# A change to a kernel

A Trainium2 kernel in raw Bass. Each change is traced through the code before it is run; then its result is given, and at the end why.

## The inputs

From the reference program:

~~~python
kernel_name = 'mk_prb_d1_jaxref_r4_40ec00'
~~~

The reference program's inputs, by name, type and shape:

~~~text
L0_attn_x: float32 [4, 512, 512]
L0_attn_wq: float32 [512, 512]
L0_attn_wk: float32 [512, 256]
L0_attn_wv: float32 [512, 256]
L0_attn_wo: float32 [512, 512]
L0_ffn_W_up: float32 [2048, 512]
L0_ffn_W_gate: float32 [2048, 512]
L0_ffn_W_down: float32 [512, 2048]
~~~

## The kernel

This version passes the check below. Parts that the changes do not touch are left out, as marked.

~~~python
import concourse.bass as bass
from concourse import mybir
from contextlib import ExitStack
import numpy as np
F32 = mybir.dt.float32
F16 = mybir.dt.float16
U32 = mybir.dt.uint32
ALU = mybir.AluOpType
ACT = mybir.ActivationFunctionType
AX = mybir.AxisListType
RMAX = bass.bass_isa.ReduceOp.max
RADD = bass.bass_isa.ReduceOp.add
P = 128
B, S, D = 4, 512, 512
H, KV, HD = 16, 8, 32
HA = H + KV
E = 2048
C = D // P
T = S // P
ET = E // P
STK = 3 * HD
ROWS = STK + 2
EPS = 1e-5
X_UP = 11
W_UP = 14
MAX_DOWN = 9
H_DOWN = 4
MAX_GROUPS = H * T // 2
def build(nc, x, wq, wk, wv, wo, w_up_t, w_gate_t, w_down_t, rope_c, rope_s, ident_in, out):
    ctx = ExitStack()
    with ctx:
        def sb(name, shape, dt):
            return ctx.enter_context(nc.sbuf_tensor(name, shape, dt))
        def sem(name):
            return ctx.enter_context(nc.semaphore(name))
        def as16(ap):
            return ap.bitcast(F16)
        x_v = x.rearrange("b (t p) d -> b p t d", p=P)
        out_v = out.rearrange("b (t p) d -> b p t d", p=P)
        t_up = sb("t_up", [P, C, E], F16)
        t_gate = sb("t_gate", [P, C, E], F16)
        w_qkv = sb("w_qkv", [P, 2, C, 1024], F16)
        w_o = sb("w_o", [P, 2, C, D], F16)
        ident = sb("identity", [P, P], F16)
# ... lines 45 to 48 left out
        x_in = sb("x_in", [P, T, D], F32)
        late = sb("late", [P, 8192], F32)
        t_down = as16(late[:, 0:4096]).rearrange("p (e d) -> p e d", e=ET)
        a_tok = as16(late[:, 4096:6144]).rearrange("p (s t d) -> p s t d", s=2, t=T)
        y = late[:, 6144:8192].rearrange("p (t d) -> p t d", t=T)
        hid_raw = sb("hid_raw", [P, 8192], F32)
        hid = as16(hid_raw[:, :]).rearrange("p (s e n) -> p s e n", s=2, e=ET)
# ... lines 56 to 62 stand in the diff
        rope_a = p32[:, 0, 0:HA * HD].rearrange("p (h d) -> p h d", d=HD)
        rope_b = p32[:, 1, 0:HA * HD].rearrange("p (h d) -> p h d", d=HD)
        xs32 = ph[:, 0, :, :].rearrange("p a b -> p (a b)").bitcast(F32).rearrange(
            "p (n d) -> p n d", n=2)
        x_tok = ph[:, 1, :, :].rearrange("p a (s d) -> p (a s) d", s=1).rearrange(
# ... lines 68 to 80 stand in the diff
        rden = sb("rden", [P, T, 1], F32)
        mx = sb("mx", [P, T, H], F32)
        m_tok = sb("m_tok", [P, T, 2, H], F16)
        m_row = sb("m_row", [2 * H, S], F16)
# ... lines 85 to 91 stand in the diff
        theta = sb("theta", [P, 3], F32)
        ntheta = sb("ntheta", [P, 3], F32)
        wmax = sb("wmax", [P, 4], F32)
        wmax_all = sb("wmax_all", [P, 4], F32)
        wpow = sb("wpow", [P, 4], F32)
        winv = sb("winv", [P, 4], F32)
# ... lines 98 to 100 left out
        minus_half = sb("minus_half", [P, T], F32)
        SC, TANH, CD, CA = (coef[:, n:n + 1] for n in (0, 1, 2, 3))
# ... lines 103 to 108 stand in the diff
            absmax_done absmax_all winv_done whi_done wlo_done
            sum_part sum_done sum_all theta_done neg_done up_t gate_t down_t coef_done setup
# ... lines 111 to 118 left out
        (const_in, wq_in, wk_in, wv_in, wo_in, x_in_s, y_in, y_out,
# ... lines 120 to 126 left out
         up_ready, gate_ready, tanh_done, t1_done, h32_ready, hid_done,
         rden_done, e_done, ef_done, attn_done,
# ... lines 129 to 134 stand in the diff
            with eng.Fori(1, H // 2) as i:
                pair(b, i)
        def ge(eng, s, value):
            if not isinstance(value, int) or value > 0:
                eng.wait_ge(s, value)
        @block.sync
        def _(sp):
            sp.dma_start(x_in[:], x_v[0]).then_inc(x_in_s, 16)
            for w, s_in, lo, n in ((wq, wq_in, 0, 512), (wk, wk_in, 512, 256), (wv, wv_in, 768, 256)):
                sp.dma_start(w_raw[:, :, lo:lo + n], w.rearrange("(c p) n -> p c n", p=P)).then_inc(s_in, 16)
# ... lines 145 to 155 stand in the diff
            for c in range(C):
                sp.dma_start(hid_v[:, c * 4:c * 4 + 4, :], down_v[:, c * 4:c * 4 + 4, :]).then_inc(down_in[c], 16)
            def rows_of_maxima(b):
                sp.wait_ge(m_row_s, b + 1)
                for part_ in range(2):
                    sp.dma_start(stk[STK + part_:STK + part_ + 1, 0:H, :],
# ... lines 162 to 172 stand in the diff
                    sp.dma_start(out_v[b - 1, :, t, :], y[:, t, :]).then_inc(y_out, 16)
            sp.wait_ge(y_out, (B - 1) * T * 16)
            sp.dma_start(y, x_v[B - 1]).then_inc(y_in, 16)
# ... lines 176 to 179 left out
        def layernorm_rstd(pool, b=0):
            pool.wait_ge(eps_done, b + 1)
            nc.gpsimd.tensor_tensor(rstd[:, 1, :], rstd[:, 0, :], minus_half[:], ALU.pow).then_inc(pow_done, 1)
        def layernorm_lo(pool, b):
            for t in range(T):
# ... lines 185 to 197 stand in the diff
                                    ALU.mult).then_inc(hid_done, 1)
            pool.wait_ge(hid_done, 2 * n + 1)
            nc.gpsimd.tensor_tensor(hid[:, 1, e, :], h32[:, j, :], hid[:, 0, e, :],
                                    ALU.subtract).then_inc(hid_done, 1)
        def attn_pool(pool, n, j, h):
            pool.wait_ge(ef_done, n + 1)
            nc.gpsimd.tensor_tensor(norm_a[:], norm_e[:, j], norm_f[:, j], ALU.add)
            hi = a_tok[:, 0, :, bass.ts(h, HD)]
            lo = a_tok[:, 1, :, bass.ts(h, HD)]
# ... lines 207 to 209 left out
        def pair_pool(b, i):
            pool = nc.gpsimd
            n = (b * (H // 2) + i) * 2
            if isinstance(i, int) and i == 0:
                ge(pool, aT_ready, b * T)
# ... lines 215 to 220 stand in the diff
            attn_pool(pool, b * H + H - 1, 1, H - 1)
        @block.gpsimd
        def _(pool):
            nc.gpsimd.memset(one[:], 1.0).then_inc(setup, 1)
# ... lines 225 to 242 stand in the diff
                last_head_pool(pool, b)
        def weight_parts():
            return [(w_raw[:, :, lo:lo + n], (w_qkv[:, 0, :, lo:lo + n], w_qkv[:, 1, :, lo:lo + n]))
                    for lo, n in ((0, 512), (512, 256), (768, 256))] + [
                        (wo_raw, (w_o[:, 0], w_o[:, 1]))]
        def attn_t_act(act, b, t):
            act.wait_ge(aT_ready, (b - 1) * T + t + 1)
            if t == 0:
# ... lines 251 to 267 stand in the diff
            hi_part(2)
            xn_out(1)
# ... lines 270 to 281 stand in the diff
                for g in range(3):
                    k = 3 * t + g
                    act.wait_ge(qkT_ready, b * 3 * T + k + 1)
# ... lines 285 to 290 stand in the diff
        def head_act(act, n, j):
            for half in range(2):
                act.wait_ge(sc_ready, 2 * n + half + 1)
                scores = psum[:, 2 * half:2 * half + 2, :]
                ge(act, pl_ready, 2 * n + half - 1)
                nc.scalar.activation(p32[:, half, :], scores, ACT.Exp, scale=SC).then_inc(p32_ready, 1)
                if half == 0:
# ... lines 298 to 306 stand in the diff
            if isinstance(i, int) and isinstance(b, int):
                act.wait_ge(coef_done, 1)
            head_act(act, n, 0)
# ... lines 310 to 319 stand in the diff
                all_pairs(act, b, pair_act)
            for t in range(T):
                attn_t_act(act, B, t)
        def layernorm_stats(dve, b):
            dve.wait_ge(x_in_s, 16 * (b + 1))
            for t in range(T):
                nc.vector.bn_stats(stats[:, t, :], x_in[:, t, :]).then_inc(mv_done, 1)
            dve.wait_ge(mv_done, b * (2 * T) + T)
            nc.vector.memset(spare[:], 0.0)
            for t in range(T):
# ... lines 330 to 336 stand in the diff
            dve.wait_ge(newton, 3 * b + 1)
            nc.vector.tensor_tensor(c, a, v, ALU.mult).then_inc(newton, 1)
            dve.wait_ge(newton, 3 * b + 2)
            nc.vector.tensor_scalar(f, c, -0.5 * 2.0 ** X_UP, 1.5 * 2.0 ** X_UP, ALU.mult,
# ... lines 341 to 355 stand in the diff
                n = b * T + t
                dve.wait_ge(qkv_ready, n + 1)
# ... lines 358 to 375 left out
                ge(dve, rlo_done, n)
                even, odd = slice(0, HD, 2), slice(1, HD, 2)
# ... lines 378 to 383 stand in the diff
                dve.wait_ge(mx_ready, b * MAX_GROUPS + g + 1)
                nc.vector.tensor_reduce(mx[:, 2 * pair:2 * pair + 2, h],
                                        psum[:, 2 * (g % 2):2 * (g % 2) + 2, :], AX.X,
                                        ALU.max).then_inc(mx_done, 1)
                if g in between:
                    between[g]()
            down = 2.0 ** -MAX_DOWN
            dve.wait_ge(mx_done, (b + 1) * MAX_GROUPS)
            nc.vector.tensor_scalar(m_tok[:, :, 0, :], mx[:], down, None, ALU.mult).then_inc(mh_done, 1)
# ... lines 393 to 408 stand in the diff
            o = psum[:, 6 + j, 0:T * (2 * HD + 1)].rearrange("p (t d) -> p t d", t=T)
            ge(dve, ef_done, n)
            nc.vector.reciprocal(rden[:], o[:, :, 2 * HD:2 * HD + 1]).then_inc(rden_done, 1)
            dve.wait_ge(rden_done, n + 1)
            ge(dve, attn_done, 2 * (n - 1))
            r = rden[:].to_broadcast([P, T, HD])
            nc.vector.tensor_tensor(norm_e[:, j], o[:, :, 0:HD], r, ALU.mult).then_inc(e_done, 1)
# ... lines 416 to 422 stand in the diff
                nc.vector.tensor_tensor(pl[:, j, 2 * half:2 * half + 2, :].rearrange("p a b -> p (a b)"),
# ... lines 424 to 431 stand in the diff
                                           ALU.mult).then_inc(t1_done, 1)
            dve.wait_ge(t1_done, n + 1)
            dve.wait_ge(gate_ready, n + 1)
# ... lines 435 to 482 stand in the diff
                                        ALU.add).then_inc(theta_done, 1)
                dve.wait_ge(theta_done, 2 * n + 1)
                nc.vector.tensor_scalar(theta[:, n:n + 1], scale[:, n:n + 1], 0.5, None, ALU.mult)
# ... lines 486 to 501 stand in the diff
                    nc.vector.tensor_tensor(out_, a, b_, ALU.mult).then_inc(coef_step, 1)
# ... lines 503 to 509 left out
                nc.vector.tensor_scalar(SC, coef[:, 4:5], float(HD) ** -0.5, None, ALU.mult)
# ... lines 511 to 536 stand in the diff
            for t in range(T):
# ... lines 538 to 540 left out
        def pe_front(pe, b):
            first = isinstance(b, int)
            def transpose8(bank, src, inc):
                for k in range(8):
                    m = nc.tensor.transpose(bank16(bank)[:, k * P:(k + 1) * P], src(k), ident[:])
                m.then_inc(inc, 1)
            def x_t(t):
                pe.wait_ge(xl_ready, b * T + t + 1)
                if t >= 2:
# ... lines 550 to 556 stand in the diff
                if t == 0:
# ... lines 558 to 570 left out
            def qk_t(t):
                pe.wait_ge(rlo_done, b * T + t + 1)
                for g in range(3):
# ... lines 574 to 576 left out
                    elif first:
                        pe.wait_ge(xnT_ready, T)
                    else:
# ... lines 580 to 586 stand in the diff
                if g >= 2:
                    pe.wait_ge(mx_done, b * MAX_GROUPS + g - 1)
                for u in range(2):
                    t = 2 * pair + u
                    m = nc.tensor.matmul(psum[:, 2 * (g % 2) + u, :], stk[0:STK, h, t * P:(t + 1) * P],
                                         stk[0:STK, H + h // 2, :], start=True, stop=True)
                m.then_inc(mx_ready, 1)
            if first:
# ... lines 595 to 601 stand in the diff
                qkv(2)
                qk_t(1)
# ... lines 604 to 643 stand in the diff
                                        m_tok[:, t, :, :].rearrange("p s h -> p (s h)"), ident[:])
            m.then_inc(mT_ready, 1)
# ... lines 646 to 676 stand in the diff
                return go
            return [step(k) for k in range(2 * ET)]
        def wo_steps(pe, b, t):
            def step(k):
                def go():
# ... lines 682 to 692 stand in the diff
                return go
            return [step(k) for k in range(3 * C)]
        def pe_pv(pe, n, j, g):
            pe.wait_ge(pl_ready, 2 * n + 2)
            ge(pe, ef_done, n - 1)
            for t in range(T):
                for kt in range(T):
                    for s_, p_part in enumerate((ph, pl)):
                        m = nc.tensor.matmul(psum[:, 6 + j, t * (2 * HD + 1):(t + 1) * (2 * HD + 1)],
# ... lines 702 to 721 stand in the diff
                else:
                    ge(pe, h32_ready, n)
                for c in range(C):
                    for s_ in range(2):
                        m = nc.tensor.matmul(psum[:, bank, :], w[:, c, bass.ts(h, P)], xn_t[:, s_, c, :],
                                             start=c == 0 and s_ == 0, stop=c == C - 1 and s_ == 1)
                m.then_inc(done, 1)
        def pair_pe(b, i):
# ... lines 730 to 759 stand in the diff
def rope_tables():
# ... lines 761 to 785 left out
~~~

## The check

Each version is built for the chip and then run in the instruction-level simulator with its race detector on. The run must end, and the outputs must be finite and agree with the reference within bounds. A version can fail by a data race, a semaphore race, a deadlock, NaN or inf, wrong values, a read of memory that it has not written, or a refusal by the build. The simulator fills memory that was never written with NaN and refuses most reads of bytes that still belong to an earlier tile.

## Change 1, to the kernel above

~~~diff
--- before.py
+++ after.py
@@ -56,7 +56,6 @@
         stk_raw = sb("stk_raw", [P, 6144], F32)
         stk = as16(stk_raw[:, :]).rearrange("p (h n) -> p h n", h=HA)
         w_raw = stk_raw[:, 0:4096].rearrange("p (c n) -> p c n", c=C)
-        wo_raw = stk_raw[:, 4096:6144].rearrange("p (c n) -> p c n", c=C)
         p32 = sb("p32", [P, 2, 2 * S], F32)
         ph = sb("ph", [P, 2, T, S], F16)
         pl = sb("pl", [P, 2, T, S], F16)
@@ -68,13 +67,16 @@
             "p (n s) d -> p n s d", n=2)
         pl_flat = pl[:, :, :, :].rearrange("p a b c -> p (a b c)")
         r32 = pl_flat[:, 0:2 * HA * HD].bitcast(F32).rearrange("p (h d) -> p h d", d=HD)
-        tk = pl_flat[:, 2 * HA * HD:2 * HA * HD + HA * STK].rearrange("p (h d) -> p h d", d=STK)
+        tk = (pl_flat[:, 2 * HA * HD:2 * HA * HD + HA * STK].rearrange("p (h d) -> p h d", d=STK),
+              ph[:, :, :, :].rearrange("p a b c -> p (a b c)")[:, 0:HA * STK].rearrange(
+                  "p (h d) -> p h d", d=STK))
         act_raw = sb("act_raw", [P, 5, D], F32)
         th = act_raw[:, 0:2, :]
         t1 = act_raw[:, 2, :]
         h32 = act_raw[:, 3:5, :]
         a_t = act_raw[:, 0:4, :].rearrange("p a b -> p (a b)").bitcast(F16).rearrange(
             "p (s c n) -> p s c n", s=2, c=C)
+        wo_raw = act_raw[:, 0:4, :]
         norm_e = sb("norm_e", [P, 2, T, HD], F32)
         norm_f = sb("norm_f", [P, 2, T, HD], F32)
         norm_a = sb("norm_a", [P, T, HD], F32)
@@ -85,7 +87,7 @@
         stats = sb("stats", [P, T, 6], F32)
         mv = sb("mv", [P, T, 2], F32)
         rstd = sb("rstd", [P, 6, T], F32)
-        sums = sb("sums", [P, 3, 64], F32)
+        sums = sb("sums", [P, 3, 2 * C], F32)
         part = sb("part", [P, 3], F32)
         total = sb("total", [P, 3], F32)
         scale = sb("scale", [P, 3], F32)
@@ -103,6 +105,7 @@
         WQ, WK, WV, WO = range(4)
         psum = ctx.enter_context(nc.psum_tensor("psum", [P, 8, 512], F32))
         BU, BG = 4, 5
+        DOWN_BANK, WO_BANK = (4, 7, 6, 7), (6, 7, 6, 7)
         def bank16(n):
             return psum[:, n, :].bitcast(F16)
         names = """const_in wq_in wk_in wv_in wo_in x_in_s y_in y_out
@@ -129,6 +132,10 @@
          aT_ready, attnT_ready, down_ready, wo_ready, y1_done, y_ready) = (s[n] for n in names)
         up_in, gate_in, down_in = ([sem(f"{w}_in{c}") for c in range(C)] for w in ("up", "gate", "down"))
         winv_step, coef_step = sem("winv_step"), sem("coef_step")
+        raws = (hid_raw, late, hid_raw)
+        flat = (t_up[:, :, :].rearrange("p c e -> p (c e)"), t_gate[:, :, :].rearrange("p c e -> p (c e)"),
+                as16(late[:, 0:4096]))
+        arrived, turned = (up_in, gate_in, down_in), (up_t, gate_t, down_t)
         block = ctx.enter_context(nc.Block())
         def all_pairs(eng, b, pair):
             pair(b, 0)
@@ -145,11 +152,13 @@
             sp.dma_start(ident[:], ident_in).then_inc(const_in, 16)
             sp.dma_start(cos_t[:], rope_c.rearrange("(t p) d -> p t d", p=P)).then_inc(const_in, 16)
             sp.dma_start(sin_t[:], rope_s.rearrange("(t p) d -> p t d", p=P)).then_inc(const_in, 16)
-            sp.dma_start(wo_raw, wo.rearrange("(c p) n -> p c n", p=P)).then_inc(wo_in, 16)
             for c in range(C):
                 sp.dma_start(hid_raw[:, c * E:(c + 1) * E], w_up_t[c * P:(c + 1) * P, :]).then_inc(up_in[c], 16)
             for c in range(C):
                 sp.dma_start(late[:, c * E:(c + 1) * E], w_gate_t[c * P:(c + 1) * P, :]).then_inc(gate_in[c], 16)
+            sp.dma_start(wo_raw, wo.rearrange("(c p) n -> p c n", p=P)).then_inc(wo_in, 16)
+            sp.wait_ge(xs_ready, T)
+            sp.dma_start(x_in[:], x_v[1]).then_inc(x_in_s, 16)
             sp.wait_ge(up_t, C)
             down_v = w_down_t.rearrange("(e p) d -> p e d", p=P)
             hid_v = hid_raw[:, :].rearrange("p (e d) -> p e d", e=ET)
@@ -162,11 +171,11 @@
                                  m_row[part_ * H:(part_ + 1) * H, :]).then_inc(m_rows, 16)
             rows_of_maxima(0)
             with sp.Fori(1, B) as b:
-                sp.wait_ge(xs_ready, b * T)
-                sp.dma_start(x_in[:], x_v[b]).then_inc(x_in_s, 16)
                 ge(sp, y_out, (b - 1) * T * 16)
                 sp.wait_ge(gate_t, C)
                 sp.dma_start(y, x_v[b - 1]).then_inc(y_in, 16)
+                sp.wait_ge(xs_ready, (b + 1) * T)
+                sp.dma_start(x_in[:], x_v[(b + 1) % B]).then_inc(x_in_s, 16)
                 rows_of_maxima(b)
                 for t in range(T):
                     sp.wait_ge(y_ready, (b - 1) * T + t + 1)
@@ -185,13 +194,15 @@
                 pool.wait_ge(xh_ready, b * T + t + 1)
                 nc.gpsimd.tensor_tensor(x_tok[:, t % 2, 1, :], xs32[:, t % 2, :], x_tok[:, t % 2, 0, :],
                                         ALU.subtract).then_inc(xl_ready, 1)
-        def rope_lo(pool, b):
+        def rope_lo(pool, b, between=lambda t: None):
             for t in range(T):
                 pool.wait_ge(rhi_done, b * T + t + 1)
-                nc.gpsimd.tensor_tensor(tk[:, 0:H, 2 * HD:3 * HD], r32[:, 0:H, :], tk[:, 0:H, HD:2 * HD],
-                                        ALU.subtract)
-                nc.gpsimd.tensor_tensor(tk[:, H:HA, 0:HD], r32[:, H:HA, :], tk[:, H:HA, HD:2 * HD],
-                                        ALU.subtract).then_inc(rlo_done, 1)
+                stack = tk[t % 2]
+                nc.gpsimd.tensor_tensor(stack[:, 0:H, 2 * HD:3 * HD], r32[:, 0:H, :],
+                                        stack[:, 0:H, HD:2 * HD], ALU.subtract)
+                nc.gpsimd.tensor_tensor(stack[:, H:HA, 0:HD], r32[:, H:HA, :],
+                                        stack[:, H:HA, HD:2 * HD], ALU.subtract).then_inc(rlo_done, 1)
+                between(t)
         def hidden_pool(pool, n, j, e):
             pool.wait_ge(h32_ready, n + 1)
             nc.gpsimd.tensor_tensor(hid[:, 0, e, :], h32[:, j, :], one[:].to_broadcast([P, D]),
@@ -215,6 +226,8 @@
             else:
                 attn_pool(pool, n - 1, 1, i * 2 - 1)
             hidden_pool(pool, n, 0, i * 2)
+            if isinstance(i, int):
+                layernorm_rstd(pool, b + 1)
             attn_pool(pool, n, 0, i * 2)
             hidden_pool(pool, n + 1, 1, i * 2 + 1)
         def last_head_pool(pool, b):
@@ -225,18 +238,36 @@
             nc.gpsimd.memset(minus_half[:], -0.5).then_inc(setup, 1)
             nc.gpsimd.memset(v_all[:, :, :, 2 * HD:2 * HD + 1], 1.0).then_inc(setup, 1)
             pool.wait_ge(setup, 3)
-            pool.wait_ge(absmax_done, 4)
-            nc.gpsimd.partition_all_reduce(wmax_all[:], wmax[:], P, RMAX).then_inc(absmax_all, 1)
-            layernorm_rstd(pool)
+            layernorm_rstd(pool, 0)
+            pool.wait_ge(absmax_done, 3)
+            nc.gpsimd.partition_all_reduce(wmax_all[:, 0:3], wmax[:, 0:3], P, RMAX).then_inc(absmax_all, 1)
             layernorm_lo(pool, 0)
-            rope_lo(pool, 0)
-            for n in range(3):
+            pool.wait_ge(wlo_done, 3)
+            pool.wait_ge(xl_ready, T)
+            nc.gpsimd.memset(stk[STK:ROWS, H:HA, :], -float(2 ** MAX_DOWN)).then_inc(setup, 1)
+            pool.wait_ge(setup, 4)
+            def sum_over_all(n):
                 pool.wait_ge(sum_done, n + 1)
                 nc.gpsimd.partition_all_reduce(total[:, n:n + 1], part[:, n:n + 1], P, RADD).then_inc(sum_all, 1)
+            def below(n, c):
+                part_ = slice(c * E, (c + 1) * E)
+                if c == 0:
+                    pool.wait_ge(theta_done, 2 * n + 2)
+                if n == 2:
+                    pool.wait_ge(gate_t, C)
+                nc.gpsimd.tensor_scalar(flat[n][:, part_], raws[n][:, part_], ntheta[:, n:n + 1], None,
+                                        ALU.is_lt).then_inc(neg_done, 1)
+            sum_over_all(0)
+            rope_lo(pool, 0, lambda t: below(0, t))
+            pool.wait_ge(absmax_done, 4)
+            nc.gpsimd.partition_all_reduce(wmax_all[:, 3:4], wmax[:, 3:4], P, RMAX).then_inc(absmax_all, 1)
+            for n in (1, 2):
+                sum_over_all(n)
+                for c in range(C):
+                    below(n, c)
             all_pairs(pool, 0, pair_pool)
             last_head_pool(pool, 0)
             with pool.Fori(1, B) as b:
-                layernorm_rstd(pool, b)
                 layernorm_lo(pool, b)
                 rope_lo(pool, b)
                 all_pairs(pool, b, pair_pool)
@@ -251,17 +282,19 @@
                 act.wait_ge(hid_done, b * 2 * H)
             nc.scalar.copy(a_t[:, :, :, t * P:(t + 1) * P].rearrange("p s c n -> p (s c) n"),
                            bank16(4 + t % 2).rearrange("p (k n) -> p k n", n=P)).then_inc(attnT_ready, 1)
-        def front_act(act, b):
+        def front_act(act, b, sums_too=None):
             first = isinstance(b, int)
             def hi_part(t):
                 act.wait_ge(xs_ready, b * T + t + 1)
                 if t >= 2:
                     act.wait_ge(xT_ready, b * T + t - 1)
+                elif t == 0:
+                    ge(act, pv_done, b * H)
                 nc.scalar.copy(x_tok[:, t % 2, 0, :], xs32[:, t % 2, :]).then_inc(xh_ready, 1)
             def xn_out(t):
                 act.wait_ge(xT_ready, b * T + t + 1)
                 nc.scalar.copy(xn_t[:, :, :, t * P:(t + 1) * P].rearrange("p s c n -> p (s c) n"),
-                               bank16(4 + t % 2).rearrange("p (k n) -> p k n", n=P)).then_inc(xnT_ready, 1)
+                               bank16(5 - t % 2).rearrange("p (k n) -> p k n", n=P)).then_inc(xnT_ready, 1)
             hi_part(0)
             hi_part(1)
             xn_out(0)
@@ -270,12 +303,16 @@
             hi_part(3)
             xn_out(2)
             xn_out(3)
+            for c in range(C):
+                if sums_too:
+                    sums_too(0, c)
             for t in range(T):
                 act.wait_ge(r32_ready, b * T + t + 1)
-                ge(act, qkT_ready, b * 3 * T + 3 * t)
-                nc.scalar.copy(tk[:, :, HD:2 * HD], r32)
-                nc.scalar.copy(tk[:, 0:H, 0:HD], r32[:, 0:H, :])
-                nc.scalar.copy(tk[:, H:HA, 2 * HD:3 * HD], r32[:, H:HA, :]).then_inc(rhi_done, 1)
+                ge(act, qkT_ready, b * 3 * T + 3 * (t - 1))
+                stack = tk[t % 2]
+                nc.scalar.copy(stack[:, :, HD:2 * HD], r32)
+                nc.scalar.copy(stack[:, 0:H, 0:HD], r32[:, 0:H, :])
+                nc.scalar.copy(stack[:, H:HA, 2 * HD:3 * HD], r32[:, H:HA, :]).then_inc(rhi_done, 1)
                 if t == 0 and not first:
                     for u in range(T):
                         attn_t_act(act, b, u)
@@ -285,6 +322,8 @@
                     nc.scalar.copy(stk[0:STK, 8 * g:8 * g + 8, t * P:(t + 1) * P],
                                    bank16(4 + k % 2)[0:STK, :].rearrange("p (h n) -> p h n", n=P)
                                    ).then_inc(stack_done, 1)
+                if sums_too:
+                    sums_too(1, t)
             act.wait_ge(mT_ready, b + 1)
             ge(act, m_rows, b * 32)
             nc.scalar.copy(m_row[:], bank16(0)[0:2 * H, 0:S]).then_inc(m_row_s, 1)
@@ -298,9 +337,11 @@
                     ge(act, pv_done, n - 1)
                 nc.scalar.activation(ph[:, j, 2 * half:2 * half + 2, :], scores, ACT.Exp,
                                      scale=SC).then_inc(exp_done, 1)
-            act.wait_ge(up_ready, n + 1)
-            ge(act, t1_done, n - 1)
-            nc.scalar.activation(th[:, j, :], psum[:, BU, :], ACT.Tanh, scale=TANH).then_inc(tanh_done, 1)
+                if half == 0:
+                    act.wait_ge(up_ready, n + 1)
+                    ge(act, t1_done, n - 1)
+                    nc.scalar.activation(th[:, j, :], psum[:, BU, :], ACT.Tanh,
+                                         scale=TANH).then_inc(tanh_done, 1)
         def pair_act(b, i):
             act = nc.scalar
             n = (b * (H // 2) + i) * 2
@@ -310,10 +351,23 @@
             head_act(act, n + 1, 1)
         @block.scalar
         def _(act):
+            def hi_weights(n):
+                src, dst = weight_parts()[n]
+                nc.scalar.activation(dst[0], src, ACT.Copy, scale=winv[:, n:n + 1]).then_inc(whi_done, 1)
+            def absolute_sums(n, c):
+                act.wait_ge(arrived[n][c], 16)
+                for k in (2 * c, 2 * c + 1):
+                    ge(act, sum_part, 2 * C * n + k)
+                    nc.scalar.activation(psum[:, 6:8, :], raws[n][:, k * E // 2:(k + 1) * E // 2], ACT.Abs,
+                                         accum_out=sums[:, n, k:k + 1]).then_inc(sum_part, 1)
             act.wait_ge(winv_done, 1)
-            for n, (src, dst) in enumerate(weight_parts()):
-                nc.scalar.activation(dst[0], src, ACT.Copy, scale=winv[:, n:n + 1]).then_inc(whi_done, 1)
-            front_act(act, 0)
+            for n in range(3):
+                hi_weights(n)
+            front_act(act, 0, absolute_sums)
+            act.wait_ge(winv_done, 2)
+            hi_weights(3)
+            for c in range(C):
+                absolute_sums(2, c)
             all_pairs(act, 0, pair_act)
             with act.Fori(1, B) as b:
                 front_act(act, b)
@@ -330,7 +384,7 @@
                 nc.vector.bn_aggr(mv[:, t, :], stats[:, t, :]).then_inc(mv_done, 1)
             dve.wait_ge(mv_done, (b + 1) * (2 * T))
             nc.vector.tensor_scalar(rstd[:, 0, :], mv[:, :, 1], EPS, None, ALU.add).then_inc(eps_done, 1)
-        def layernorm_rest(dve, b, before_tile):
+        def layernorm_scale(dve, b):
             dve.wait_ge(pow_done, b + 1)
             v, r, a, c, f = (rstd[:, k, :] for k in range(5))
             nc.vector.tensor_tensor(a, r, r, ALU.mult).then_inc(newton, 1)
@@ -341,15 +395,15 @@
                                     ALU.add).then_inc(newton, 1)
             dve.wait_ge(newton, 3 * b + 3)
             nc.vector.tensor_tensor(rstd[:, 5, :], f, r, ALU.mult).then_inc(rstd_done, 1)
-            dve.wait_ge(rstd_done, b + 1)
-            for t in range(T):
-                if t >= 2:
-                    dve.wait_ge(xl_ready, b * T + t - 1)
-                elif t == 0:
-                    ge(dve, pv_done, b * H)
-                nc.vector.tensor_scalar(xs32[:, t % 2, :], x_in[:, t, :], mv[:, t, 0:1], rstd[:, 5, t:t + 1],
-                                        ALU.subtract, ALU.mult).then_inc(xs_ready, 1)
-        def qk_dve(dve, b):
+        def layernorm_apply(dve, b, t):
+            if t == 0:
+                dve.wait_ge(rstd_done, b + 1)
+                ge(dve, pv_done, b * H - 1)
+            if t >= 2:
+                dve.wait_ge(xl_ready, b * T + t - 1)
+            nc.vector.tensor_scalar(xs32[:, t % 2, :], x_in[:, t, :], mv[:, t, 0:1], rstd[:, 5, t:t + 1],
+                                    ALU.subtract, ALU.mult).then_inc(xs_ready, 1)
+        def qk_dve(dve, b, between=lambda t: None):
             if isinstance(b, int):
                 dve.wait_ge(const_in, 48)
             for t in range(T):
@@ -378,6 +432,7 @@
                 nc.vector.tensor_tensor(r32[:, :, even], rope_a[:, :, even], rope_b[:, :, odd], ALU.add)
                 nc.vector.tensor_tensor(r32[:, :, odd], rope_a[:, :, odd], rope_b[:, :, even],
                                         ALU.add).then_inc(r32_ready, 1)
+                between(t)
         def maxima_dve(dve, b, between):
             for g in range(MAX_GROUPS):
                 h, pair = g // 2, g % 2
@@ -393,16 +448,20 @@
             dve.wait_ge(mh_done, b + 1)
             nc.vector.scalar_tensor_tensor(m_tok[:, :, 1, :], mx[:], down, m_tok[:, :, 0, :], ALU.mult,
                                            ALU.subtract).then_inc(ml_done, 1)
+        def y_after(dve, b):
+            return {8: lambda: y_down(dve, b, 2), 14: lambda: y_down(dve, b, 3),
+                    18: lambda: y_attn(dve, b, 0), 22: lambda: y_attn(dve, b, 1),
+                    26: lambda: y_attn(dve, b, 2), 30: lambda: y_attn(dve, b, 3)}
         def y_down(dve, b, t):
             n = (b - 1) * T + t
             dve.wait_ge(down_ready, n + 1)
-            nc.vector.scalar_tensor_tensor(y[:, t, :], psum[:, 6 + t % 2, :], CD, y[:, t, :], ALU.mult,
+            nc.vector.scalar_tensor_tensor(y[:, t, :], psum[:, DOWN_BANK[t], :], CD, y[:, t, :], ALU.mult,
                                            ALU.add).then_inc(y1_done, 1)
         def y_attn(dve, b, t):
             n = (b - 1) * T + t
             dve.wait_ge(wo_ready, n + 1)
             dve.wait_ge(y1_done, n + 1)
-            nc.vector.scalar_tensor_tensor(y[:, t, :], psum[:, 4 + t % 2, :], CA, y[:, t, :], ALU.mult,
+            nc.vector.scalar_tensor_tensor(y[:, t, :], psum[:, WO_BANK[t], :], CA, y[:, t, :], ALU.mult,
                                            ALU.add).then_inc(y_ready, 1)
         def normalise(dve, n, j):
             dve.wait_ge(pv_done, n + 1)
@@ -416,7 +475,7 @@
             dve.wait_ge(e_done, n + 1)
             nc.vector.tensor_tensor(norm_f[:, j], o[:, :, HD:2 * HD], r, ALU.mult).then_inc(ef_done, 1)
         def head_dve(dve, n, j, first):
-            for half in range(2):
+            def lo_part(half):
                 dve.wait_ge(exp_done, 2 * n + half + 1)
                 if half == 0:
                     ge(dve, pv_done, n - 1)
@@ -424,8 +483,7 @@
                                         p32[:, half, :],
                                         ph[:, j, 2 * half:2 * half + 2, :].rearrange("p a b -> p (a b)"),
                                         ALU.subtract).then_inc(pl_ready, 1)
-            if not first:
-                normalise(dve, n - 1, 1 - j)
+            lo_part(0)
             dve.wait_ge(tanh_done, n + 1)
             ge(dve, h32_ready, n)
             nc.vector.scalar_tensor_tensor(t1, th[:, j, :], 1.0, psum[:, BU, :], ALU.add,
@@ -435,48 +493,47 @@
             ge(dve, hid_done, 2 * (n - 1))
             nc.vector.scalar_tensor_tensor(h32[:, j, :], t1, 2.0 ** -(H_DOWN + 2 * X_UP), psum[:, BG, :],
                                            ALU.mult, ALU.mult).then_inc(h32_ready, 1)
+            lo_part(1)
+            if not first:
+                normalise(dve, n - 1, 1 - j)
         def pair_dve(b, i):
             dve = nc.vector
             n = (b * (H // 2) + i) * 2
             head_dve(dve, n, 0, isinstance(i, int))
+            if isinstance(i, int):
+                layernorm_stats(dve, b + 1)
             head_dve(dve, n + 1, 1, False)
+            if isinstance(i, int):
+                layernorm_scale(dve, b + 1)
         def last_head_dve(dve, b):
             normalise(dve, b * H + H - 1, 1)
         @block.vector
         def _(dve):
-            layernorm_stats(dve, 0)
-            for n, ((src, _), s_in) in enumerate(zip(weight_parts(), (wq_in, wk_in, wv_in, wo_in))):
+            def largest(n, s_in):
                 dve.wait_ge(s_in, 16)
-                nc.vector.tensor_reduce(wmax[:, n:n + 1], src, AX.XY, ALU.max,
+                nc.vector.tensor_reduce(wmax[:, n:n + 1], weight_parts()[n][0], AX.XY, ALU.max,
                                         apply_absolute_value=True).then_inc(absmax_done, 1)
-            dve.wait_ge(absmax_all, 1)
-            nc.vector.tensor_scalar(wmax_all[:], wmax_all[:], 2.0 ** -100, 2.0 ** 100, ALU.max,
-                                    ALU.min).then_inc(winv_step, 1)
-            dve.wait_ge(winv_step, 1)
-            nc.vector.tensor_scalar(wpow[:].bitcast(U32), wmax_all[:].bitcast(U32), 0x7F800000, None,
-                                    ALU.bitwise_and).then_inc(winv_step, 1)
-            dve.wait_ge(winv_step, 2)
-            nc.vector.reciprocal(winv[:], wpow[:]).then_inc(winv_step, 1)
-            dve.wait_ge(winv_step, 3)
-            nc.vector.tensor_scalar(winv[:], winv[:], 2.0 ** W_UP, None, ALU.mult).then_inc(winv_done, 1)
-            dve.wait_ge(winv_done, 1)
-            layernorm_rest(dve, 0, before_tile=None)
-            for n, (src, dst) in enumerate(weight_parts()):
+            def exponents(lo, hi, k):
+                some = slice(lo, hi)
+                dve.wait_ge(absmax_all, k + 1)
+                nc.vector.tensor_scalar(wmax_all[:, some], wmax_all[:, some], 2.0 ** -100, 2.0 ** 100,
+                                        ALU.max, ALU.min).then_inc(winv_step, 1)
+                dve.wait_ge(winv_step, 3 * k + 1)
+                nc.vector.tensor_scalar(wpow[:, some].bitcast(U32), wmax_all[:, some].bitcast(U32),
+                                        0x7F800000, None, ALU.bitwise_and).then_inc(winv_step, 1)
+                dve.wait_ge(winv_step, 3 * k + 2)
+                nc.vector.reciprocal(winv[:, some], wpow[:, some]).then_inc(winv_step, 1)
+                dve.wait_ge(winv_step, 3 * k + 3)
+                nc.vector.tensor_scalar(winv[:, some], winv[:, some], 2.0 ** W_UP, None,
+                                        ALU.mult).then_inc(winv_done, 1)
+                dve.wait_ge(winv_done, k + 1)
+            def lo_weights(n):
+                src, dst = weight_parts()[n]
                 dve.wait_ge(whi_done, n + 1)
                 nc.vector.scalar_tensor_tensor(dst[1], src, winv[:, n:n + 1], dst[0], ALU.mult,
                                                ALU.subtract).then_inc(wlo_done, 1)
-            raws = (hid_raw, late, hid_raw)
-            flat = (t_up[:, :, :].rearrange("p c e -> p (c e)"), t_gate[:, :, :].rearrange("p c e -> p (c e)"),
-                    as16(late[:, 0:4096]))
-            arrived, turned = (up_in, gate_in, down_in), (up_t, gate_t, down_t)
-            def matrix(n):
-                for c in range(C):
-                    dve.wait_ge(arrived[n][c], 16)
-                    nc.vector.tensor_reduce(
-                        sums[:, n, 16 * c:16 * c + 16],
-                        raws[n][:, c * E:(c + 1) * E].rearrange("p (g k) -> p g k", k=P), AX.X, ALU.add,
-                        apply_absolute_value=True).then_inc(sum_part, 1)
-                dve.wait_ge(sum_part, C * (n + 1))
+            def thresholds(n):
+                dve.wait_ge(sum_part, 2 * C * (n + 1))
                 nc.vector.tensor_reduce(part[:, n:n + 1], sums[:, n, :], AX.X, ALU.add).then_inc(sum_done, 1)
                 dve.wait_ge(sum_all, n + 1)
                 nc.vector.tensor_scalar(scale[:, n:n + 1], total[:, n:n + 1], 1.0 / (E * D), 1e-8, ALU.mult,
@@ -486,16 +543,12 @@
                 nc.vector.tensor_scalar(ntheta[:, n:n + 1], scale[:, n:n + 1], -0.5, None,
                                         ALU.mult).then_inc(theta_done, 1)
                 dve.wait_ge(theta_done, 2 * n + 2)
-                if n == 2:
-                    dve.wait_ge(gate_t, C)
-                for c in range(C):
-                    part_ = slice(c * E, (c + 1) * E)
-                    nc.vector.tensor_scalar(flat[n][:, part_], raws[n][:, part_], ntheta[:, n:n + 1], None,
-                                            ALU.is_lt).then_inc(neg_done, 1)
-                    dve.wait_ge(neg_done, C * n + c + 1)
-                    nc.vector.scalar_tensor_tensor(flat[n][:, part_], raws[n][:, part_], theta[:, n:n + 1],
-                                                   flat[n][:, part_], ALU.is_gt,
-                                                   ALU.subtract).then_inc(turned[n], 1)
+            def ternary(n, c):
+                part_ = slice(c * E, (c + 1) * E)
+                dve.wait_ge(neg_done, C * n + c + 1)
+                nc.vector.scalar_tensor_tensor(flat[n][:, part_], raws[n][:, part_], theta[:, n:n + 1],
+                                               flat[n][:, part_], ALU.is_gt,
+                                               ALU.subtract).then_inc(turned[n], 1)
             def coefficients():
                 def step(out_, a, b_):
                     nonlocal k
@@ -511,26 +564,40 @@
                 nc.vector.tensor_scalar(TANH, scale[:, 0:1], 0.5 * 2.0 ** -X_UP, None, ALU.mult)
                 nc.vector.tensor_scalar(CD, coef[:, 7:8], 2.0 ** (H_DOWN - 1), None, ALU.mult)
                 nc.vector.tensor_scalar(CA, coef[:, 5:6], 2.0 ** -W_UP, None, ALU.mult).then_inc(coef_done, 1)
-            dve.wait_ge(wlo_done, 4)
-            nc.vector.memset(stk[STK:ROWS, H:HA, :], -float(2 ** MAX_DOWN)).then_inc(setup, 1)
-            qk_dve(dve, 0)
+            layernorm_stats(dve, 0)
+            for n, s_in in enumerate((wq_in, wk_in, wv_in)):
+                largest(n, s_in)
+            exponents(0, 3, 0)
+            layernorm_scale(dve, 0)
+            layernorm_apply(dve, 0, 0)
+            layernorm_apply(dve, 0, 1)
             for n in range(3):
-                matrix(n)
+                lo_weights(n)
+            layernorm_apply(dve, 0, 2)
+            layernorm_apply(dve, 0, 3)
+            thresholds(0)
+            qk_dve(dve, 0, lambda t: ternary(0, t))
+            largest(3, wo_in)
+            thresholds(1)
+            exponents(3, 4, 1)
+            for c in range(C):
+                ternary(1, c)
+            maxima_dve(dve, 0, {10: lambda: lo_weights(3), 20: lambda: thresholds(2)})
+            for c in range(C):
+                ternary(2, c)
             coefficients()
-            dve.wait_ge(coef_done, 1)
-            maxima_dve(dve, 0, {})
             all_pairs(dve, 0, pair_dve)
             with dve.Fori(1, B) as b:
+                layernorm_apply(dve, b, 0)
+                layernorm_apply(dve, b, 1)
                 last_head_dve(dve, b - 1)
-                layernorm_stats(dve, b)
-                layernorm_rest(dve, b, before_tile=None)
                 dve.wait_ge(y_in, 16 * b)
                 y_down(dve, b, 0)
+                layernorm_apply(dve, b, 2)
+                layernorm_apply(dve, b, 3)
+                y_down(dve, b, 1)
                 qk_dve(dve, b)
-                y_down(dve, b, 1)
-                maxima_dve(dve, b, {8: lambda: y_down(dve, b, 2), 16: lambda: y_down(dve, b, 3),
-                                    20: lambda: y_attn(dve, b, 0), 24: lambda: y_attn(dve, b, 1),
-                                    28: lambda: y_attn(dve, b, 2), 31: lambda: y_attn(dve, b, 3)})
+                maxima_dve(dve, b, y_after(dve, b))
                 all_pairs(dve, b, pair_dve)
             last_head_dve(dve, B - 1)
             dve.wait_ge(y_in, 16 * B)
@@ -550,7 +617,9 @@
                     pe.wait_ge(xnT_ready, b * T + t - 1)
                 elif t == 0:
                     ge(pe, h32_ready, b * H)
-                transpose8(4 + t % 2, lambda k: x_tok[:, t % 2, k // C, (k % C) * P:(k % C + 1) * P],
+                elif not first:
+                    pe.wait_ge(y1_done, (b - 1) * T + 1)
+                transpose8(5 - t % 2, lambda k: x_tok[:, t % 2, k // C, (k % C) * P:(k % C + 1) * P],
                            xT_ready)
             def qkv(t):
                 pe.wait_ge(xnT_ready, b * T + t + 1)
@@ -580,7 +649,7 @@
                         pe.wait_ge(attnT_ready, b * T)
                     for h in range(8):
                         m = nc.tensor.transpose(bank16(4 + k % 2)[0:STK, h * P:(h + 1) * P],
-                                                tk[:, 8 * g + h, :], ident[:])
+                                                tk[t % 2][:, 8 * g + h, :], ident[:])
                     m.then_inc(qkT_ready, 1)
             def maxima(g):
                 h, pair = g // 2, g % 2
@@ -595,7 +664,7 @@
                 pe.wait_ge(const_in, 48)
                 for t in range(T):
                     x_t(t)
-                pe.wait_ge(wlo_done, 4)
+                pe.wait_ge(wlo_done, 3)
                 for t in range(2):
                     qkv(t)
                 qk_t(0)
@@ -604,40 +673,44 @@
                 qkv(3)
                 qk_t(2)
                 qk_t(3)
-                pe.wait_ge(qkv_used, T)
-                pe.wait_ge(stack_done, 3 * T)
-                for g in range(MAX_GROUPS):
-                    maxima(g)
+                tail = []
             else:
-                run_tail(pe, down_steps(pe, b, 0))
-                for t in range(T):
-                    x_t(t)
+                run_tail(pe, down_steps(pe, b, 0)[PE_EARLY:])
+                x_t(0)
+                tail = [f for t in (1, 2, 3) for f in down_steps(pe, b, t)]
+                tail += [f for t in range(T) for f in wo_steps(pe, b, t)]
+                def some(n):
+                    run_tail(pe, tail[:n])
+                    del tail[:n]
+                some(12)
+                x_t(1)
+                some(4)
+                x_t(2)
+                some(4)
+                x_t(3)
+                some(4)
                 qkv(0)
+                attn_t_pe(pe, b, 0)
+                attn_t_pe(pe, b, 1)
                 qkv(1)
-                attn_t_pe(pe, b)
+                attn_t_pe(pe, b, 2)
+                attn_t_pe(pe, b, 3)
                 qk_t(0)
                 qkv(2)
-                run_tail(pe, down_steps(pe, b, 1))
                 qk_t(1)
                 qkv(3)
+                some(8)
                 qk_t(2)
-                tail = []
-                for t in (2, 3):
-                    tail += down_steps(pe, b, t)
-                for t in range(T):
-                    tail += wo_steps(pe, b, t)
-                run_tail(pe, tail[:16])
-                tail = tail[16:]
+                some(20)
                 qk_t(3)
-                run_tail(pe, tail[:8])
-                tail = tail[8:]
-                pe.wait_ge(qkv_used, (b + 1) * T)
-                pe.wait_ge(stack_done, (b + 1) * 3 * T)
-                for g in range(MAX_GROUPS):
-                    maxima(g)
-                    lo = len(tail) * g // MAX_GROUPS
-                    hi = len(tail) * (g + 1) // MAX_GROUPS
-                    run_tail(pe, tail[lo:hi])
+                some(8)
+            pe.wait_ge(qkv_used, (b + 1) * T)
+            pe.wait_ge(stack_done, (b + 1) * 3 * T)
+            for g in range(MAX_GROUPS):
+                maxima(g)
+                lo = len(tail) * g // MAX_GROUPS
+                hi = len(tail) * (g + 1) // MAX_GROUPS
+                run_tail(pe, tail[lo:hi])
             pe.wait_ge(ml_done, b + 1)
             for t in range(T):
                 m = nc.tensor.transpose(bank16(0)[0:2 * H, t * P:(t + 1) * P],
@@ -646,31 +719,34 @@
         def run_tail(pe, steps):
             for step in steps:
                 step()
-        def attn_t_pe(pe, b):
-            pe.wait_ge(attn_done, b * 2 * H)
-            for t in range(T):
-                if t < 2 and isinstance(b, int):
-                    pe.wait_ge(h32_ready, B * H)
-                elif t < 2:
-                    pe.wait_ge(xnT_ready, (b + 1) * T)
-                else:
-                    pe.wait_ge(attnT_ready, (b - 1) * T + t - 1)
-                for k in range(8):
-                    m = nc.tensor.transpose(bank16(4 + t % 2)[:, k * P:(k + 1) * P],
-                                            a_tok[:, k // C, t, (k % C) * P:(k % C + 1) * P], ident[:])
-                m.then_inc(aT_ready, 1)
+        def attn_t_pe(pe, b, t):
+            if t == 0:
+                pe.wait_ge(attn_done, b * 2 * H)
+            if t < 2 and isinstance(b, int):
+                pe.wait_ge(h32_ready, B * H)
+                pe.wait_ge(y1_done, (B - 1) * T + 1)
+            elif t < 2:
+                pe.wait_ge(xnT_ready, (b + 1) * T)
+            else:
+                pe.wait_ge(attnT_ready, (b - 1) * T + t - 1)
+            for k in range(8):
+                m = nc.tensor.transpose(bank16(4 + t % 2)[:, k * P:(k + 1) * P],
+                                        a_tok[:, k // C, t, (k % C) * P:(k % C + 1) * P], ident[:])
+            m.then_inc(aT_ready, 1)
         def down_steps(pe, b, t):
             def step(k):
                 def go():
                     e, s_ = k // 2, k % 2
-                    if k == 0 and t == 0:
+                    if t == 0 and k == 0:
+                        pe.wait_ge(t1_done, b * H)
+                        pe.wait_ge(hid_done, b * 2 * H - 2)
+                    if t == 0 and e == ET - 1 and s_ == 0:
                         pe.wait_ge(hid_done, b * 2 * H)
-                        pe.wait_ge(ef_done, b * H - 1)
-                    if k == 0 and t == 1:
+                    if t in (1, 2) and k == 0:
                         pe.wait_ge(ef_done, b * H)
-                    if k == 0 and t >= 2:
-                        pe.wait_ge(y1_done, (b - 1) * T + t - 1)
-                    m = nc.tensor.matmul(psum[:, 6 + t % 2, :], hid[:, s_, e, t * P:(t + 1) * P],
+                    if t == 3 and k == 0:
+                        pe.wait_ge(y1_done, (b - 1) * T + 2)
+                    m = nc.tensor.matmul(psum[:, DOWN_BANK[t], :], hid[:, s_, e, t * P:(t + 1) * P],
                                          t_down[:, e, :], start=k == 0, stop=k == 2 * ET - 1)
                     if k == 2 * ET - 1:
                         m.then_inc(down_ready, 1)
@@ -682,11 +758,11 @@
                     c, (ap, wp) = k // 3, ((0, 0), (0, 1), (1, 0))[k % 3]
                     if k == 0 and t == 0:
                         pe.wait_ge(attnT_ready, b * T)
-                    if k == 0 and t == 0 and not isinstance(b, int):
-                        pe.wait_ge(stack_done, (b + 1) * 3 * T)
+                    if k == 0 and t < 2:
+                        pe.wait_ge(y1_done, (b - 1) * T + t + 3)
                     if k == 0 and t >= 2:
                         pe.wait_ge(y_ready, (b - 1) * T + t - 1)
-                    m = nc.tensor.matmul(psum[:, 4 + t % 2, :], a_t[:, ap, c, t * P:(t + 1) * P],
+                    m = nc.tensor.matmul(psum[:, WO_BANK[t], :], a_t[:, ap, c, t * P:(t + 1) * P],
                                          w_o[:, wp, c, :], start=k == 0, stop=k == 3 * C - 1)
                     if k == 3 * C - 1:
                         m.then_inc(wo_ready, 1)
@@ -702,20 +778,23 @@
                                              p_part[:, j, kt, t * P:(t + 1) * P], v_all[:, kt, g, :],
                                              start=kt == 0 and s_ == 0, stop=kt == T - 1 and s_ == 1)
             m.then_inc(pv_done, 1)
-        def head_pe(pe, b, n, j, i, previous):
-            h = i * 2 + j
+        PE_EARLY = 8
+        def pe_last(pe, b):
+            run_tail(pe, down_steps(pe, b, 0)[:PE_EARLY])
+            pe_pv(pe, b * H - 1, 1, KV - 1)
+        def scores_pe(pe, b, n, h, i, first):
             for half in range(2):
-                if not previous:
-                    if half == 0:
-                        pe.wait_ge(m_row_s, b + 1)
-                        pe.wait_ge(m_rows, 32 * (b + 1))
-                else:
+                if not first:
                     pe.wait_ge(exp_done, 2 * (n - 1) + half + 1)
+                elif half == 0:
+                    pe.wait_ge(m_row_s, b + 1)
+                    pe.wait_ge(m_rows, 32 * (b + 1))
                 for u in range(2):
                     kt = 2 * half + u
                     m = nc.tensor.matmul(psum[:, kt, :], stk[0:ROWS, H + i, kt * P:(kt + 1) * P],
                                          stk[0:ROWS, h, :], start=True, stop=True)
                 m.then_inc(sc_ready, 1)
+        def up_gate_pe(pe, n, h):
             for w, bank, done in ((t_up, BU, up_ready), (t_gate, BG, gate_ready)):
                 if bank == BU:
                     ge(pe, t1_done, n)
@@ -730,30 +809,37 @@
             pe = nc.tensor
             n = (b * (H // 2) + i) * 2
             start = isinstance(i, int)
-            if start and isinstance(b, int):
-                pe.wait_ge(up_t, C)
-                pe.wait_ge(gate_t, C)
-                pe.wait_ge(setup, 4)
-            if start and not isinstance(b, int):
-                pe.wait_ge(y_ready, b * T)
-            head_pe(pe, b, n, 0, i, not start)
-            if not start:
+            if start:
+                if isinstance(b, int):
+                    pe.wait_ge(up_t, C)
+                    pe.wait_ge(gate_t, C)
+                    pe.wait_ge(setup, 4)
+                up_gate_pe(pe, n, i * 2)
+                scores_pe(pe, b, n, i * 2, i, True)
+            else:
+                scores_pe(pe, b, n, i * 2, i, False)
+                up_gate_pe(pe, n, i * 2)
                 pe_pv(pe, n - 1, 1, i - 1)
-            head_pe(pe, b, n + 1, 1, i, True)
+            scores_pe(pe, b, n + 1, i * 2 + 1, i, False)
+            up_gate_pe(pe, n + 1, i * 2 + 1)
+            if start:
+                ge(pe, y_ready, b * T)
             pe_pv(pe, n, 0, i)
         @block.tensor
         def _(pe):
             pe_front(pe, 0)
             all_pairs(pe, 0, pair_pe)
-            pe_pv(pe, H - 1, 1, KV - 1)
             pe.wait_ge(down_t, C)
+            pe_last(pe, 1)
             with pe.Fori(1, B) as b:
                 pe_front(pe, b)
                 all_pairs(pe, b, pair_pe)
-                pe_pv(pe, b * H + H - 1, 1, KV - 1)
-            run_tail(pe, down_steps(pe, B, 0))
-            attn_t_pe(pe, B)
-            for t in range(1, T):
+                pe_last(pe, b + 1)
+            run_tail(pe, down_steps(pe, B, 0)[PE_EARLY:])
+            run_tail(pe, down_steps(pe, B, 1))
+            for t in range(T):
+                attn_t_pe(pe, B, t)
+            for t in (2, 3):
                 run_tail(pe, down_steps(pe, B, t))
             for t in range(T):
                 run_tail(pe, wo_steps(pe, B, t))
~~~

### Trace

1. The diff in order.
 - `wo_raw` moves from `stk_raw[:, 4096:6144]` to `act_raw[:, 0:4, :]`. `tk` becomes a pair, one in `pl` and one in `ph`. `sums` shrinks from 64 to 8 columns.
 - `DOWN_BANK` and `WO_BANK` are added. `raws`, `flat`, `arrived` and `turned` are hoisted.
 - SP: the `wo` load moves later, and x for b+1 is prefetched into `x_in`.
 - Pool: `rope_lo` takes `between`; `layernorm_rstd(b + 1)` moves into the first pair; the all-reduces are split 3+1; the `stk` memset and the `is_lt` passes (`below`) come to Pool.
 - ACT: the `xn_out` bank is swapped; `sums_too` and `tk[t % 2]` come in; tanh moves between the halves; `hi_weights(3)` and `absolute_sums(2, c)` follow `front_act(act, 0, ...)`.
 - DVE: layernorm is split; `exponents`, `lo_weights`, `thresholds` and `ternary` appear; `maxima_dve(dve, 0, {10: ..., 20: ...})`; y work goes to new banks.
 - PE: `x_t` banks are swapped, the tail steps are rearranged, and `pe_last`, `scores_pe` and `up_gate_pe` appear.

2. `wo_raw`: `act_raw` has 5×512 columns, so `0:4` gives [P, 4, 512], the size of the wo tile. It overlaps `th`, `t1` and part of `h32`. Does anything write those before wo has been read? Their first writers are tanh, t1 and the `h32` write in `all_pairs`. On ACT, `hi_weights(3)` precedes the pairs. On DVE, `lo_weights(3)` sits inside `maxima_dve`, and tanh for head 0 could only write after `exp` of half 0, whose scores wait `m_row_s`, after the maxima. Closed.

3. `tk[1]`: `HA * STK` = 24·96 = 2304 f16 of the 4096 in `ph`, over `xs32` (0:2048) and the start of `x_tok`. Is anything still reading those? ACT first writes it at t=1, after `xn_out(3)` waited `xT_ready` 4. PE's transposes behind that count waited `xl_ready` 4, so Pool's reads of `xs32` are also done. The reuse at t=2 of `tk[0]` waits `qkT_ready` ≥ 3·(2-1) = 3, the three groups of transposes of t=0. Closed.

4. `stk` memset on Pool: `w_raw` still overlies `stk_raw[:, 0:4096]`. The memset follows `pool.wait_ge(wlo_done, 3)`, so the three weight reads are finished. `setup` reaches 4 and PE waits `setup` 4. Closed.

5. `absolute_sums`: columns k = 2c, 2c+1 run 0..7, which matches `2 * C` = 8. The input is E/2 = 1024 elements and the output `psum[:, 6:8, :]` is 2·512, fp32, which ScalarE may write to PSUM. Successive writes wait `sum_part` 8n+k, so they are ordered. `thresholds(n)` waits 8(n+1): 8, 16, 24. The qkv banks are in lines left out. `maxima` uses banks 0 to 3 behind `qkv_used`, and no printed line of the first front puts PE on 6 or 7. No conflict shows in printed lines.

6. The start, by hand.
 - Pool's `layernorm_rstd(pool, 0)` waits `eps_done` 1, which DVE's stats give first. `absmax_done` 3 comes from three `largest` calls. `absmax_all` 1 lets `exponents(0, 3, 0)` run, with `winv_step` at 1, 2, 3 and `winv_done` at 1.
 - ACT then does `hi_weights` 0..2, so `whi_done` = 3. DVE's `lo_weights` 0..2 wait 1, 2, 3 and give `wlo_done` 3.
 - `layernorm_apply` 2 and 3 wait `xl_ready` 1 and 2; Pool provides them before its `wlo_done` wait. ACT's `absolute_sums(0, c)` gives `sum_part` 8. `thresholds(0)` waits `sum_all` 1 from `sum_over_all(0)`, which Pool reaches. This part advances.

7. The rope phase: Pool calls `below(0, t)` after each t, giving `neg_done` t+1; `ternary(0, t)` waits exactly that. ACT does `sums_too(1, t)` each t, giving `sum_part` 16. DVE then runs `largest(3, wo_in)`, so `absmax_done` = 4. Pool gives `absmax_all` 2 and `sum_all` 2, which serve `thresholds(1)` and `exponents(3, 4, 1)`. That gives `winv_done` = 2. Pool's `below(1, c)` gives `neg_done` 5..8 for `ternary(1, c)`. This part advances too.

8. DVE enters `maxima_dve(dve, 0, {10: lambda: lo_weights(3), 20: lambda: thresholds(2)})`. `MAX_GROUPS` is 16·4//2 = 32. Groups g = 0..10 pass through `mx_ready` 1..11. After g=10, `lo_weights(3)` issues `dve.wait_ge(whi_done, 4)`. Who gives the fourth increment? Only `hi_weights(3)` on ACT; `for n in range(3)` gave three.

9. Where does ACT stand? `hi_weights(3)` is written after `front_act(act, 0, absolute_sums)` and after `act.wait_ge(winv_done, 2)`, which is satisfied. The end of `front_act`, at the level of its own body, is `act.wait_ge(mT_ready, b + 1)`, here `mT_ready` ≥ 1, followed by the `m_row` copy. ACT therefore has to pass `mT_ready` 1 before it reaches `hi_weights(3)`.

10. Who increments `mT_ready`? PE, at the end of `pe_front`: `m.then_inc(mT_ready, 1)` after `pe.wait_ge(ml_done, b + 1)`, so `ml_done` ≥ 1. `ml_done` is raised only by the last instruction of `maxima_dve`, after all 32 groups and after `dve.wait_ge(mx_done, (b + 1) * MAX_GROUPS)`, that is 32. With DVE halted after g=10, `mx_done` is 11. PE itself stops in `maxima(g)`: g=13 waits `mx_done` ≥ 12.

11. The cycle: DVE waits `whi_done` 4 ← ACT waits `mT_ready` 1 ← PE waits `mx_done`, and later `ml_done` ← DVE. Could another path break it? The waits on each sequencer block that engine's own stream, and no other printed code raises `whi_done` or `mT_ready`. The g=20 callback has the same shape: `thresholds(2)` wants `sum_part` 24, whose last eight come from `absolute_sums(2, c)`, also after `front_act`. The cycle is independent of timing.

12. Remaining places, briefly.
 - SP's prefetch of `x_v[1]` waits `xs_ready` 4, after DVE's last read of `x_in` for batch 0.
 - `(b + 1) % B` at b=3 loads x[0] again, for the extra stats of b+1=4.
 - `DOWN_BANK[0]` = 4 at the batch end waits `t1_done` b·H, the last read of `BU`.
 - `WO_BANK` reuse waits `y1_done` and `y_ready`.
 All of these later-batch paths come after the point where batch 0 stops.

13. Weighing: one fault is certain on every schedule, the wait cycle among DVE, ACT and PE inside batch 0's maxima. No race was found before it in the printed code. An unseen bank choice in qkv is the only open point against banks 6 and 7. The forecast is that the kernel never gets past group 10 of the first maxima and is reported as a deadlock.

Verdict before the run: it deadlocks (chance of passing: 3 in 100).

### Result

The version deadlocked.

~~~text
DeadlockException: Deadlock detected!
simulate(): machine quiescent with 57 timeline(s) still parked — deadlock:
  core 0 I-1152: parked on SemWait { wait: SyncWait { sync_type: semaphore, id: 111, ant_name: Some("whi_done"), wait_mode: sem_ge_imm, wait_value: Some(4), wait_reg: None }, receive_overhead_ns: 7 }
  core 0 I-203: parked on SemWait { wait: SyncWait { sync_type: semaphore, id: 114, ant_name: Some("sum_done"), wait_mode: sem_ge_imm, wait_value: Some(3), wait_reg: None }, receive_overhead_ns: 35 }
[cut]
~~~

## Trying a fix

Step 11 found this: `whi_done` 4 is DVE's parked wait, `sum_done` 3 Pool's behind it. ACT's work must precede `mT_ready`. The same slip recurs: `y_down(dve, b, 1)` precedes `qk_dve`, but PE has run 24 of 32 steps before `attn_t_pe(pe, b, 2)` needs ACT behind `r32_ready`.

~~~diff
--- before.py
+++ after.py
@@ -283,5 +283,5 @@
             nc.scalar.copy(a_t[:, :, :, t * P:(t + 1) * P].rearrange("p s c n -> p (s c) n"),
                            bank16(4 + t % 2).rearrange("p (k n) -> p k n", n=P)).then_inc(attnT_ready, 1)
-        def front_act(act, b, sums_too=None):
+        def front_act(act, b, sums_too=None, before_maxima=lambda: None):
             first = isinstance(b, int)
             def hi_part(t):
@@ -325,4 +325,5 @@
                 if sums_too:
                     sums_too(1, t)
+            before_maxima()
             act.wait_ge(mT_ready, b + 1)
             ge(act, m_rows, b * 32)
@@ -364,9 +365,10 @@
             for n in range(3):
                 hi_weights(n)
-            front_act(act, 0, absolute_sums)
-            act.wait_ge(winv_done, 2)
-            hi_weights(3)
-            for c in range(C):
-                absolute_sums(2, c)
+            def last_weights():
+                act.wait_ge(winv_done, 2)
+                hi_weights(3)
+                for c in range(C):
+                    absolute_sums(2, c)
+            front_act(act, 0, absolute_sums, last_weights)
             all_pairs(act, 0, pair_act)
             with act.Fori(1, B) as b:
@@ -596,6 +598,6 @@
                 layernorm_apply(dve, b, 2)
                 layernorm_apply(dve, b, 3)
+                qk_dve(dve, b)
                 y_down(dve, b, 1)
-                qk_dve(dve, b)
                 maxima_dve(dve, b, y_after(dve, b))
                 all_pairs(dve, b, pair_dve)
~~~

ACT now reaches `whi_done` 4 and `sum_part` 24 with only `winv_done` 2 and the down loads before it, neither of which needs the maxima. In later batches `qk_dve` frees ACT and PE, and PE's `some(8)` completes tile 1 before `y_down`. Tile 3 still waits `y1_done` 2, issued before the maxima. Remaining risk: left-out PSUM banks against `psum[:, 6:8, :]`, and races that the deadlock hid. Chance of passing: 77 in 100.

The patched version passed the check.

The run passed and bears out the two moves together; no run tested the `y_down` hunk alone, and the patched version was not run on a chip. The patch cures the fault: ACT's last weight work now precedes its `mT_ready` wait. It gives up the change's placing of tile 1's `y_down` before the rope work. The code shows another way, which no run tested: keep that placing and put `some(12)` in place of `some(4)` just before `qkv(0)`, so that PE finishes tile 1 first.

## Why change 1 failed

The deciding rule comes from the code: an engine's stream stops at an unmet wait, so nothing written after a wait can serve it, even through other engines. Before the change all four `dst[0]` writes came before `front_act(act, 0)`, and the down sums were reduced on DVE itself before its maxima.

The cycle in batch 1, which the failing run never reached, follows the same rule. `y_down(dve, b, 1)` needs all 32 steps of tile 1, and PE's last 8 stand in the `some(8)` after `qkv(3)`. PE stops sooner, in `attn_t_pe(pe, b, 2)`, on an `attnT_ready` count that ACT raises only after the first `r32_ready` of `qk_dve(dve, b)`. Before the change `qk_dve(dve, b)` came before `y_down(dve, b, 1)`.

A chip would hang too: the Trainium skill's page "Debugging Trainium Hangs" names an unsatisfiable set of semaphore waits.

The trace in hindsight. Steps 8 to 11 decided it and hold. Step 13 undercounts with "one fault is certain on every schedule": the printed code also holds a certain cycle in batch 1, where `y_down(dve, b, 1)` precedes `qk_dve(dve, b)`. Step 12 went over later batches without testing that order. Its closing sentence is false for its first item: SP's load of `x_v[1]` waits `xs_ready` 4, which DVE gives before the maxima, so it lies before the point where batch 0 stops. Step 5's doubt about the qkv banks rested on left-out lines; the patched version still has those ACT writes to banks 6 and 7, and the check raised nothing there.

To carry over. When work is moved within a stream or between streams, trace each wait in it back to its producer, and check that the producer's stream does not first wait, directly or through other engines, for something that the waiting stream gives only after that wait. After finding one cycle, check the order of every other moved wait in later trips as well.
